# A change to a kernel

A Trainium2 kernel in raw Bass. Each change is traced through the code before it is run; then its result is given, and at the end why.

## The inputs

From the reference program:

~~~python
kernel_name = 'mk_sandwich_d1_jaxref_r8_b5ac5e'
~~~

The reference program's inputs, by name, type and shape:

~~~text
L0_attn_x: float32 [8, 256, 128]
L0_attn_Wq: float32 [128, 128]
L0_attn_bq: float32 [128]
L0_attn_Wk: float32 [128, 128]
L0_attn_bk: float32 [128]
L0_attn_Wv: float32 [128, 128]
L0_attn_bv: float32 [128]
L0_attn_q_conv: float32 [128, 4]
L0_attn_k_conv: float32 [128, 4]
L0_attn_v_conv: float32 [128, 4]
L0_attn_Wa: float32 [128, 16]
L0_attn_ba: float32 [16]
L0_attn_Wb: float32 [128, 16]
L0_attn_bb: float32 [16]
L0_attn_Wg: float32 [128, 128]
L0_attn_bg: float32 [128]
L0_attn_gn_scale: float32 [128]
L0_attn_gn_bias: float32 [128]
L0_attn_Wo: float32 [128, 128]
L0_attn_bo: float32 [128]
L0_ffn_norm_weight: float32 [128]
L0_ffn_router_weight: float32 [8, 128]
L0_ffn_gate_up_weight: float32 [8, 704, 128]
L0_ffn_down_weight: float32 [8, 128, 352]
L0_ffn_residual_alpha: float32 []
~~~

## The kernel

This version passes the check below. Parts that the changes do not touch are left out, as marked.

~~~python
import concourse.bass as bass
from concourse import mybir
from contextlib import ExitStack
F32 = mybir.dt.float32
ALU = mybir.AluOpType
ACT = mybir.ActivationFunctionType
AX = mybir.AxisListType
P = 128
B, S = 8, 256
H, D = 16, 8
NE, HID = 8, 352
C = 8
NH = 2
SH = S // NH
CH = SH // C
NC = S // C
T = B * S // P
G = 4
TG = T // G
N = TG * P
KW = 4
PAD = S + KW - 1
LN_EPS, GN_EPS, RMS_EPS, QK_EPS = 1e-5, 1e-5, 1e-6, 1e-6
HC = [(0, 128), (128, 128), (256, 96)]
NLOW = C * (C - 1) // 2
LOW = [sum(C - 1 - k for k in range(i)) for i in range(C)]
DB = 64
NB = S // DB
CB = DB // C
SLOTS = D + C
RING = 4
DL = D // 2
SLOTS_DVE = [1, 3, 5, 7, 8, 9, 10, 11, 12]
class Steps:
    def __init__(self, eng, sem):
        self.eng, self.sem, self.n = eng, sem, 0
    def step(self, ins):
        ins.then_inc(self.sem, 1)
        self.n = self.n + 1
    def link(self, ins):
        self.step(ins)
        self.eng.wait_ge(self.sem, self.n)
    def wait(self):
        self.eng.wait_ge(self.sem, self.n)
def group(g):
    return g // 2, TG * (g % 2)
# ... lines 47 to 65 left out
def products(s):
    return 2 if D <= s < SLOTS - 1 else 1
def build(nc, x, Wq, bq, Wk, bk, Wv, bv, q_conv, k_conv, v_conv, Wa, ba, Wb, bb, Wg, bg,
          gn_scale, gn_bias, Wo, bo, norm_w, router_t, gu_t, down_t, res_alpha, conv_rows, head_mask, batch_mask, out):
    ctx = ExitStack()
    with ctx:
        def sb(name, shape):
            return ctx.enter_context(nc.sbuf_tensor(name, shape, F32))
        def sem(name):
            return ctx.enter_context(nc.semaphore(name))
        qkv_d = nc.dram_tensor("qkv_scratch", [NH, 3, B, P, SH], F32, kind="Internal").ap()
        ab_d = nc.dram_tensor("ab_scratch", [NH, 2, B, H, SH], F32, kind="Internal").ap()
        o_d = nc.dram_tensor("o_scratch", [NB, B, P, DB], F32, kind="Internal").ap()
        w_proj = sb("w_proj", [P, 4, P])
        w_tap = sb("w_tap", [P, 3, KW, P])
        w_ab = sb("w_ab", [P, 2 * H])
        w_o = sb("w_o", [P, P])
# ... lines 83 to 88 left out
        normw_sb = sb("normw_sb", [P, 1])
        alpha_sb = sb("alpha_sb", [P, 1])
        bo_row = sb("bo_row", [1, P])
        ones_row = sb("ones_row", [1, P])
        ident = sb("ident", [P, P])
        h_mask = sb("h_mask", [P, P])
        b_mask = sb("b_mask", [P, B])
        mhalf = sb("mhalf", [P, TG])
# ... lines 97 to 101 left out
        gateT = sb("gateT", [P, B, S])
        qs = sb("qs", [P, 2, 3, TG, P])
# ... lines 104 to 108 left out
        wx = sb("wx", [P, S, D])
        us = sb("us", [P, S, D])
        ring = sb("ring", [P, 2 * RING * C * D * (D + 1)])
        ws = ring[:, :].rearrange("p (c r d e) -> p c r d e", c=2 * RING, r=C, d=D)
        states = sb("states", [P, NC + 1, D * D])
        outer = sb("outer", [P, 2, D * D, C + 1])
        slots_buf = sb("slots_buf", [P, SLOTS * DB * D])
# ... lines 116 to 129 left out
        rms = sb("rms", [P, T])
        gn_part = sb("gn_part", [P, 2, NB])
        gn_s = sb("gn_s", [P, 8])
        gn_rhs = sb("gn_rhs", [P, 2, B])
        gn_ab = sb("gn_ab", [P, 2, B])
        r_a = sb("r_a", [P, T, NE])
        r_b = sb("r_b", [P, T, NE])
        r_one = sb("r_one", [P, T, NE])
        r_two = sb("r_two", [P, T, NE])
        comb = sb("comb", [P, T, NE])
        r_s = sb("r_s", [P, 6, T])
        conv_r = slots_buf[:, 0:3 * KW * P].rearrange("p (w k f) -> p w k f", w=3, k=KW)
        square = ring[:, 0:2 * D * SH]
        kk = ring[:, 0:NLOW * CH * D].rearrange("p (m c e) -> p m c e", m=NLOW, c=CH)
        TMP = (C - 1) * CH * D
# ... lines 145 to 149 left out
        gu_w = raw[:, :, :, :, :].rearrange("p a w d t -> p (a w d t)")[:, 0:NE * 2 * HID].rearrange("p (e n) -> p e n", e=NE)
        down_w = ring[:, 0:NE * 3 * P].rearrange("p (e j n) -> p e j n", e=NE, j=3)
        gT = qn[:, :, :].rearrange("p t d -> p (t d)").rearrange("p (n b t) -> p n b t", n=NB, b=B)
        yT = wx[:, :, :].rearrange("p t d -> p (t d)").rearrange("p (b t) -> p b t", b=B)
        h_all = kn[:, :, :].rearrange("p t d -> p (t d)").rearrange("p (i f) -> p i f", i=T)
        nm_all = us[:, :, :].rearrange("p t d -> p (t d)").rearrange("p (i f) -> p i f", i=T)
        xnT = qn[:, :, :].rearrange("p t d -> p (t d)")
        gated = slots_buf[:, 0:2 * N].rearrange("p (k n) -> p k n", k=2)
        hidden = slots_buf[:, 2 * N:8 * N].rearrange("p (k w n) -> p k w n", k=2, w=3)
        banks = ctx.enter_context(nc.psum_tensor("banks", [P, 8, N], F32))
        x_in = [sem(f"x_in{g}") for g in range(G)]
        w_early, w_in, row_in = sem("w_early"), sem("w_in"), sem("row_in")
        gu_in, down_in = sem("gu_in"), sem("down_in")
# ... lines 163 to 167 left out
        og_out = [sem(f"og_out{n}") for n in range(NB)]
# ... lines 169 to 171 left out
        const_ready, tap_ready, biases_ready = sem("const_ready"), sem("tap_ready"), sem("biases_ready")
        var_ready, rstd_ready = sem("var_ready"), sem("rstd_ready")
        xn_ready, xT_psum, xnT_ready = sem("xn_ready"), sem("xT_psum"), sem("xnT_ready")
# ... lines 175 to 179 left out
        qk_ready, qk_psum, aq_moved = sem("qk_ready"), sem("qk_psum"), sem("aq_moved")
# ... lines 181 to 187 left out
        shift_ready, ln_ready = sem("shift_ready"), sem("ln_ready")
        rms_in, rms_ready = sem("rms_in"), sem("rms_ready")
        logit_psum, exp_in, exp_done = sem("logit_psum"), sem("exp_in"), sem("exp_done")
        gu_psum, gate_done, hid_ready = sem("gu_psum"), sem("gate_done"), sem("hid_ready")
        down_psum, acc_done = sem("down_psum"), sem("acc_done")
        result_ready = sem("result_ready")
        block = ctx.enter_context(nc.Block())
        N_EARLY, N_W, N_ROW = 11, 12, 4
        x_v = x.rearrange("(b h p) f -> h p b f", h=NH, p=P)
        @block.sync
        def _(sp):
            for g in range(G):
                h, b0 = group(g)
                sp.dma_start(x_bh[:, b0:b0 + TG, h, :], x_v[h, :, b0:b0 + TG, :]).then_inc(x_in[g], 16)
                if g == 0:
                    sp.dma_start(conv_r, conv_rows.partition_broadcast(P)).then_inc(w_early, 16)
                    for i, w in enumerate((Wq, Wk, Wv, Wg)):
                        sp.dma_start(w_proj[:, i, :], w).then_inc(w_early, 16)
                    sp.dma_start(w_ab[:, 0:H], Wa).then_inc(w_early, 16)
                    sp.dma_start(w_ab[:, H:2 * H], Wb).then_inc(w_early, 16)
            for g in range(G):
                h, b0 = group(g)
                for w in range(3):
                    sp.wait_ge(silu_ready, 3 * g + w + 1)
                    sp.dma_start(qkv_d[h, w, b0:b0 + TG].rearrange("b p t -> p b t"),
                                 qs[:, g % 2, w, :, :]).then_inc(qs_out[g], 16)
                if g % 2:
                    sp.wait_ge(qs_out[g - 1], 3 * 16)
                    sp.wait_ge(qs_out[g], 3 * 16)
                    for w in (0, 1):
                        sp.dma_start(raw[:, h, w, :, :], qkv_d[h, w].rearrange("b (h d) t -> (b h) d t", h=H)
# ... lines 219 to 221 left out
            sp.wait_ge(u_ready, NH)
            sp.dma_start(gu_w, gu_t).then_inc(gu_in, 16)
            for n in range(NB):
                sp.wait_ge(og_sum, n + 1)
                sp.dma_start(o_d[n].rearrange("b (h d) t -> (b h) d t", h=H), og[:, n]).then_inc(og_out[n], 16)
                if n == NB - 1:
                    for k in range(NB - 1):
                        sp.dma_start(gT[:, k], o_d[k].rearrange("b p t -> p b t")).then_inc(gT_in, 16)
                sp.wait_ge(og_out[n], 16)
            sp.dma_start(gT[:, NB - 1], o_d[NB - 1].rearrange("b p t -> p b t")).then_inc(gT_in, 16)
            for q, (h0, m) in enumerate(HC):
                sp.dma_start(down_w[0:m, :, q, :], down_t[:, h0:h0 + m, :].rearrange("e p n -> p e n")).then_inc(down_in, 16)
            for g in range(G):
                sp.wait_ge(result_ready, g + 1)
                sp.dma_start(out.rearrange("(i p) f -> p i f", p=P)[:, g * TG:(g + 1) * TG, :],
                             x_all[:, g * TG:(g + 1) * TG, :]).then_inc(out_done, 16)
            sp.wait_ge(out_done, G * 16)
        @block.scalar
        def _(act):
# ... lines 241 to 256 left out
            def squares(h):
                act.wait_ge(raw_in[h], 2 * 16)
                if h:
                    act.wait_ge(u_ready, h)
                nc.scalar.activation(square, raw[:, h, 0:2].rearrange("p w d t -> p (w d t)"),
                                     ACT.Square).then_inc(sq_ready, 1)
                act.wait_ge(ss_ready, h + 1)
                nc.scalar.activation(rn[:, :, :], ss[:, :, :], ACT.Sqrt).then_inc(root_ready, 1)
            def move_aq(h):
                act.wait_ge(qk_psum, h + 1)
                nc.scalar.copy(aq_low[:, :, h * CH:(h + 1) * CH],
                               banks[:, 6, 0:NLOW * CH].rearrange("p (m c) -> p m c", m=NLOW)).then_inc(aq_moved, 1)
                nc.scalar.copy(aq_diag[:, :, h * CH:(h + 1) * CH],
                               banks[:, 7, 0:C * CH].rearrange("p (m c) -> p m c", m=C)).then_inc(aq_moved, 1)
# ... lines 271 to 330 left out
            for b in range(B):
                nc.scalar.activation(yT[:, b, :].rearrange("p (n t) -> p n t", n=NB), gT[:, :, b, :], ACT.Identity,
                                     scale=gn_ab[:, 0, b:b + 1], bias=gn_ab[:, 1, b:b + 1]).then_inc(y_aff, 1)
            for g in range(G):
                act.wait_ge(shift_ready, g + 1)
                if g >= 2:
                    act.wait_ge(ln_used, g - 1)
                for j in range(TG):
                    i = g * TG + j
                    nc.scalar.activation(xn[:, g % 2, j, :], banks[:, 4 + g, j * P:(j + 1) * P], ACT.Identity,
                                         scale=rstd[:, i:i + 1], bias=shift[:, i:i + 1]).then_inc(ln_ready, 1)
            for g in range(G):
                act.wait_ge(xT_psum, G + g + 1)
                nc.scalar.activation(xnT[:, g * N:(g + 1) * N], banks[:, g, :], ACT.Copy,
                                     scale=normw_sb[:, 0:1]).then_inc(xnT_ready, 1)
            act.wait_ge(exp_in, 1)
            nc.scalar.activation(r_b[:, :, :], r_a[:, :, :], ACT.Exp).then_inc(exp_done, 1)
            with act.Fori(0, G) as blk:
                for e in range(NE):
                    for j, (_, m) in enumerate(HC):
                        k = 3 * e + j
                        act.wait_ge(gu_psum, blk * 3 * NE + (k + 1))
                        act.wait_ge(hid_ready, blk * 3 * NE + max(k, 1))
                        nc.scalar.activation(gated[0:m, k % 2, :], banks[0:m, 2 * (k % 2), :],
                                             ACT.Silu).then_inc(gate_done, 1)
            for g in range(G):
                act.wait_ge(shift_ready, G + g + 1)
                for j in range(TG):
                    i = g * TG + j
                    nc.scalar.activation(nm_all[:, i, :], h_all[:, i, :], ACT.Identity,
                                         scale=rstd[:, i:i + 1], bias=shift[:, i:i + 1]).then_inc(ln_ready, 1)
        @block.gpsimd
        def _(pool):
# ... lines 364 to 367 left out
            gp.affine_select(out=ident[:, :], in_=ident[:, :], compare_op=ALU.not_equal, fill=1.0, base=0,
                             pattern=[[-1, P]], channel_multiplier=1).then_inc(const_ready, 1)
            gp.memset(x_pad[:, :, 0:KW - 1], 0.0).then_inc(const_ready, 1)
            gp.memset(ones_row[:, :], 1.0).then_inc(const_ready, 1)
            def root(n):
                pool.wait_ge(var_ready, n + 1)
                k = (n % G) * TG
                gp.tensor_tensor(rstd[:, k:k + TG], mv[:, k:k + TG, 1], mhalf[:, :], ALU.pow).then_inc(rstd_ready, 1)
            root(0)
            root(1)
            gp.memset(states[:, 0, 0:D * DL], 0.0).then_inc(scan, 1)
            gp.memset(states[:, 0, D * DL:D * D], 0.0).then_inc(scan, 1)
            gp.iota(ranks[:, :], pattern=[[-1, NE]], base=NE, channel_multiplier=0,
                    allow_small_or_imprecise_dtypes=True).then_inc(const_ready, 1)
            root(2)
            root(3)
            k4 = kn[:, :, :].rearrange("p (c r) e -> p r c e", r=C)
            q4 = qn[:, :, :].rearrange("p (c r) e -> p r c e", r=C)
            for h in range(NH):
                c0, c1 = h * CH, (h + 1) * CH
                pool.wait_ge(ab_out[h], 32)
                pool.dma_start(ab_bh[:, h, :, :], ab_d[h].rearrange("k b h t -> (b h) k t")).then_inc(ab_in[h], 16)
                pool.wait_ge(ab_in[h], 16)
                al = ab_bh[:, h, 0, :].rearrange("p (c r) -> p r c", r=C)
                for i in range(C - 1):
                    own.step(gp.tensor_copy(dec[:, LOW[i], c0:c1], al[:, i + 1, :]))
                own.step(gp.tensor_copy(gc[:, 0, c0:c1], al[:, 0, :]))
                own.wait()
                for i in range(C - 3, -1, -1):
                    n = C - 2 - i
# ... lines 398 to 430 left out
            for n in range(NB):
                pool.wait_ge(scan, 8 * CB * (n + 1) + 2)
                for s in range(SLOTS):
# ... lines 434 to 437 left out
                    out_product(gp, slots, s, n, qn, states, us, aq_low, aq_diag, slots_pool)
            pool.wait_ge(gn_var, 1)
            gp.tensor_tensor(gn_s[:, 4:5], gn_s[:, 3:4], mhalf[:, 0:1], ALU.pow).then_inc(gn_rstd, 1)
            for g in range(G):
                root(G + g)
            for g in range(G):
                root(2 * G + g)
            for g in range(G):
                pool.wait_ge(rms_in, g + 1)
                k = g * TG
                gp.tensor_tensor(rms[:, k:k + TG], rms[:, k:k + TG], mhalf[:, :], ALU.pow).then_inc(rms_ready, 1)
            for g in range(G):
                root(3 * G + g)
        @block.vector
        def _(dve):
            own = Steps(dve, vec)
            v = nc.vector
            roots = [0]
            def statistics(g, src):
                for j in range(TG):
                    own.step(v.bn_stats(stats[:, g * TG + j, :], src(j)))
                own.wait()
                for j in range(TG):
                    own.step(v.bn_aggr(mv[:, g * TG + j, :], stats[:, g * TG + j, :]))
                own.wait()
                k = slice(g * TG, (g + 1) * TG)
                v.tensor_scalar(mv[:, k, 1], mv[:, k, 1], LN_EPS, None, ALU.add).then_inc(var_ready, 1)
            def await_root():
                roots[0] += 1
                dve.wait_ge(rstd_ready, roots[0])
            def scale_shift(g):
                await_root()
                k = slice(g * TG, (g + 1) * TG)
                v.scalar_tensor_tensor(shift[:, k], mv[:, k, 0], -1.0, rstd[:, k], ALU.mult, ALU.mult).then_inc(shift_ready, 1)
# ... lines 472 to 487 left out
            def ln_in(g):
                h, b0 = group(g)
                k = g * TG
                dve.wait_ge(x_in[g], 16)
                statistics(g, lambda j: x_bh[:, b0 + j, h, :])
                await_root()
                if g >= 2:
                    dve.wait_ge(xT_psum, g - 1)
                for j in range(TG):
                    v.tensor_scalar(xn[:, g % 2, j, :], x_bh[:, b0 + j, h, :], mv[:, k + j, 0:1], rstd[:, k + j:k + j + 1],
                                    ALU.subtract, ALU.mult).then_inc(xn_ready, 1)
            def edges(g):
                for w in range(3):
                    dve.wait_ge(proj_psum, 5 * g + w + 1)
                    for t in range(KW - 1):
                        col = banks[:, 1 + w, :].rearrange("p (b t) -> p b t", b=TG)[:, :, t]
                        v.tensor_scalar(col, col, conv_b[:, w, KW - 2 - t:KW - 1 - t], None,
                                        ALU.subtract).then_inc(edge_ready, 1)
# ... lines 506 to 635 left out
            for g in range(G):
# ... lines 637 to 639 left out
                own.link(v.scalar_tensor_tensor(rms[:, k], mv[:, k, 1], -LN_EPS, rms[:, k], ALU.add, ALU.mult))
                v.tensor_scalar(rms[:, k], rms[:, k], RMS_EPS, None, ALU.add).then_inc(rms_in, 1)
                for j in range(TG):
                    i = g * TG + j
                    own.step(v.tensor_scalar(h_all[:, i, :], x_all[:, i, :], mv[:, i, 0:1], rstd[:, i:i + 1],
                                             ALU.subtract, ALU.mult))
            own.wait()
            for g in range(G):
                dve.wait_ge(rms_ready, g + 1)
                for j in range(TG):
                    i = g * TG + j
                    v.tensor_scalar(nm_all[:, i, :], h_all[:, i, :], rms[:, i:i + 1], None, ALU.mult).then_inc(xn_ready, 1)
            dve.wait_ge(logit_psum, 1)
            dve.wait_ge(const_ready, 4)
            lg = banks[:, 4, 0:T * NE].rearrange("p (i e) -> p i e", e=NE)
            bc = lambda k: r_s[:, k, :].unsqueeze(2).broadcast_to([P, T, NE])
            own.link(v.tensor_reduce(r_s[:, 0, :], lg, AX.X, ALU.max))
            v.tensor_tensor(r_a[:, :, :], lg, bc(0), ALU.subtract).then_inc(exp_in, 1)
            dve.wait_ge(exp_done, 1)
            own.link(v.tensor_reduce(r_s[:, 1, :], r_b[:, :, :], AX.X, ALU.add))
            own.link(v.reciprocal(r_s[:, 1, :], r_s[:, 1, :]))
            own.link(v.tensor_tensor(r_b[:, :, :], r_b[:, :, :], bc(1), ALU.mult))
            for one, k in ((r_one, 2), (r_two, 3)):
                own.link(v.tensor_reduce(r_s[:, k, :], r_b[:, :, :], AX.X, ALU.max))
                own.link(v.tensor_tensor(r_a[:, :, :], r_b[:, :, :], bc(k), ALU.is_equal))
                own.link(v.tensor_tensor(r_a[:, :, :], r_a[:, :, :],
                                         ranks[:, :].unsqueeze(1).broadcast_to([P, T, NE]), ALU.mult))
                own.link(v.tensor_reduce(r_s[:, 4, :], r_a[:, :, :], AX.X, ALU.max))
                own.link(v.tensor_tensor(one[:, :, :], r_a[:, :, :], bc(4), ALU.is_equal))
                if k == 2:
                    own.link(v.scalar_tensor_tensor(r_b[:, :, :], one[:, :, :], -2.0, r_b[:, :, :], ALU.mult, ALU.add))
            own.link(v.tensor_tensor(r_s[:, 4, :], r_s[:, 2, :], r_s[:, 3, :], ALU.add))
# ... lines 672 to 674 left out
            for k in (2, 3):
                own.step(v.tensor_tensor(r_s[:, k, :], r_s[:, k, :], r_s[:, 4, :], ALU.mult))
            own.wait()
            own.step(v.tensor_tensor(r_one[:, :, :], r_one[:, :, :], bc(2), ALU.mult))
            own.link(v.tensor_tensor(r_two[:, :, :], r_two[:, :, :], bc(3), ALU.mult))
            v.tensor_tensor(comb[:, :, :], r_one[:, :, :], r_two[:, :, :], ALU.add).then_inc(acc_done, 1)
            dve.wait_ge(acc_done, 1)
            v.memset(r_a[:, :, :], 0.0).then_inc(hid_ready, 1)
            with dve.Fori(0, G) as blk:
                def accumulate(e):
                    dve.wait_ge(down_psum, blk * NE + (e + 1))
                    for j in range(TG):
                        acc = h_all[:, bass.ds(blk * TG + j, 1), :].rearrange("p a f -> p (a f)")
                        ins = v.scalar_tensor_tensor(
                            acc, banks[:, 4 + e % 2, j * P:(j + 1) * P],
                            comb[:, bass.ds(blk * TG + j, 1), e], acc, ALU.mult, ALU.add)
                        ins.then_inc(acc_done, 1)
                for e in range(NE):
                    for j, (_, m) in enumerate(HC):
                        k = 3 * e + j
                        dve.wait_ge(gate_done, blk * 3 * NE + (k + 1))
                        v.tensor_tensor(hidden[0:m, e % 2, j, :], gated[0:m, k % 2, :],
                                        banks[0:m, 2 * (k % 2) + 1, :], ALU.mult).then_inc(hid_ready, 1)
                    if e >= 1:
                        accumulate(e - 1)
                        dve.wait_ge(acc_done, blk * NE * TG + (e * TG + 1))
                accumulate(NE - 1)
                dve.wait_ge(acc_done, blk * NE * TG + (NE * TG + 1))
            for g in range(G):
                statistics(g, lambda j: h_all[:, g * TG + j, :])
                if g:
                    scale_shift(g - 1)
            scale_shift(G - 1)
            for g in range(G):
                tl = slice(g * TG, (g + 1) * TG)
                dve.wait_ge(ln_ready, (G + g + 1) * TG)
                v.tensor_tensor(x_all[:, tl, :], x_all[:, tl, :], nm_all[:, tl, :], ALU.add).then_inc(result_ready, 1)
        @block.tensor
        def _(pe):
            mm = nc.tensor.matmul
            pe.wait_ge(const_ready, 3)
            def transpose(g):
                pe.wait_ge(xn_ready, (g + 1) * TG)
                if g:
                    pe.wait_ge(xnT_ready, g)
                for j in range(TG):
                    ins = nc.tensor.transpose(banks[:, 0, j * P:(j + 1) * P], xn[:, g % 2, j, :], ident[:, :])
                ins.then_inc(xT_psum, 1)
            def sum_qk(h):
                pe.wait_ge(qk_ready, C * (h + 1))
                if h:
                    pe.wait_ge(aq_moved, 2 * h)
                for m0, m1, bank in ((0, NLOW, 6), (NLOW, NLOW + C, 7)):
                    for e in range(D):
                        ins = mm(banks[:, bank, 0:(m1 - m0) * CH], ident[:, :], qk[:, m0:m1, :, e],
                                 start=(e == 0), stop=(e == D - 1))
                ins.then_inc(qk_psum, 1)
# ... lines 732 to 775 left out
            for g in range(G):
                for j in range(TG):
                    i = g * TG + j
                    pe.wait_ge(y_ready, i // NH + 1)
                    dst = banks[:, 4 + g, j * P:(j + 1) * P]
                    mm(dst, yT[:, i // NH, (i % NH) * P:(i % NH + 1) * P], w_o[:, :], start=True, stop=False)
                    ins = mm(dst, ones_row[:, :], bo_row[:, :], start=False, stop=True)
                ins.then_inc(wo_psum, 1)
            for g in range(G):
                pe.wait_ge(xn_ready, (G + g + 1) * TG)
                for j in range(TG):
                    ins = nc.tensor.transpose(banks[:, g, j * P:(j + 1) * P], nm_all[:, g * TG + j, :], ident[:, :])
                ins.then_inc(xT_psum, 1)
            pe.wait_ge(xnT_ready, 2 * G)
            for i in range(T):
                ins = mm(banks[:, 4, i * NE:(i + 1) * NE], xnT[:, i * P:(i + 1) * P], w_router[:, :], start=True, stop=True)
            ins.then_inc(logit_psum, 1)
            pe.wait_ge(gu_in, 16)
            pe.wait_ge(down_in, 48)
            pe.wait_ge(exp_in, 1)
            with pe.Fori(0, G) as blk:
                rhs = xnT[:, bass.ds(blk * N, N)]
                def down(e):
                    pe.wait_ge(hid_ready, blk * 3 * NE + (3 * (e + 1) + 1))
                    pe.wait_ge(acc_done, blk * NE * TG + (max(e - 1, 0) * TG + 1))
                    for j in range(TG):
                        for q, (_, m) in enumerate(HC):
                            ins = mm(banks[:, 4 + e % 2, j * P:(j + 1) * P], hidden[0:m, e % 2, q, j * P:(j + 1) * P],
                                     down_w[0:m, e, q, :], start=(q == 0), stop=(q == 2))
                    ins.then_inc(down_psum, 1)
                for e in range(NE):
                    for j, (h0, m) in enumerate(HC):
                        k = 3 * e + j
                        pe.wait_ge(hid_ready, blk * 3 * NE + max(k, 1))
                        mm(banks[0:m, 2 * (k % 2), :], gu_w[:, e, h0:h0 + m], rhs, start=True, stop=True)
                        mm(banks[0:m, 2 * (k % 2) + 1, :], gu_w[:, e, HID + h0:HID + h0 + m], rhs,
                           start=True, stop=True).then_inc(gu_psum, 1)
                    if e >= 1:
                        down(e - 1)
                down(NE - 1)
_INS = ['L0_attn_x', 'L0_attn_Wq', 'L0_attn_bq', 'L0_attn_Wk', 'L0_attn_bk', 'L0_attn_Wv', 'L0_attn_bv',
        'L0_attn_q_conv', 'L0_attn_k_conv', 'L0_attn_v_conv', 'L0_attn_Wa', 'L0_attn_ba', 'L0_attn_Wb', 'L0_attn_bb',
        'L0_attn_Wg', 'L0_attn_bg', 'L0_attn_gn_scale', 'L0_attn_gn_bias', 'L0_attn_Wo', 'L0_attn_bo',
        'L0_ffn_norm_weight', 'L0_ffn_router_weight', 'L0_ffn_gate_up_weight', 'L0_ffn_down_weight',
        'L0_ffn_residual_alpha']
def kernel(**inputs):
# ... lines 822 to 833 left out
    for name in _INS:
        a = _np.ascontiguousarray(laid[name])
        arrays[f"in_{name}_dram"] = a
        args.append(nc.dram_tensor(f"in_{name}_dram", a.shape, _mybir.dt.from_np(a.dtype), kind="ExternalInput").ap())
# ... lines 838 to 842 left out
    for name, a in masks.items():
        arrays[f"in_{name}_dram"] = a
        args.append(nc.dram_tensor(f"in_{name}_dram", a.shape, _mybir.dt.from_np(a.dtype), kind="ExternalInput").ap())
    res = nc.dram_tensor("out_0_dram", (B * S, P), F32, kind="ExternalOutput").ap()
# ... lines 847 to 850 left out
~~~

## The check

Each version is built for the chip and then run in the instruction-level simulator with its race detector on. The run must end, and the outputs must be finite and agree with the reference within bounds. A version can fail by a data race, a semaphore race, a deadlock, NaN or inf, wrong values, a read of memory that it has not written, or a refusal by the build. The simulator fills memory that was never written with NaN and refuses most reads of bytes that still belong to an earlier tile.

## Change 1, to the kernel above

~~~diff
--- before.py
+++ after.py
@@ -2,6 +2,7 @@
 from concourse import mybir
 from contextlib import ExitStack
 F32 = mybir.dt.float32
+I32 = mybir.dt.int32
 ALU = mybir.AluOpType
 ACT = mybir.ActivationFunctionType
 AX = mybir.AxisListType
@@ -30,6 +31,10 @@
 SLOTS = D + C
 RING = 4
 DL = D // 2
+NT = (B * S * 2 + NE * (P - 1)) // P
+ROW = P + 2
+TPG = 4
+XG = -(-NT // TPG)
 SLOTS_DVE = [1, 3, 5, 7, 8, 9, 10, 11, 12]
 class Steps:
     def __init__(self, eng, sem):
@@ -76,6 +81,8 @@
         qkv_d = nc.dram_tensor("qkv_scratch", [NH, 3, B, P, SH], F32, kind="Internal").ap()
         ab_d = nc.dram_tensor("ab_scratch", [NH, 2, B, H, SH], F32, kind="Internal").ap()
         o_d = nc.dram_tensor("o_scratch", [NB, B, P, DB], F32, kind="Internal").ap()
+        xs_d = nc.dram_tensor("routed_rows", [XG * TPG * P, ROW], F32, kind="Internal").ap()
+        y_d = nc.dram_tensor("expert_rows", [2 * B * S + P, P], F32, kind="Internal").ap()
         w_proj = sb("w_proj", [P, 4, P])
         w_tap = sb("w_tap", [P, 3, KW, P])
         w_ab = sb("w_ab", [P, 2 * H])
@@ -90,6 +97,7 @@
         alpha_sb = sb("alpha_sb", [P, 1])
         bo_row = sb("bo_row", [1, P])
         ones_row = sb("ones_row", [1, P])
+        zeros = sb("zeros", [P, P])
         ident = sb("ident", [P, P])
         h_mask = sb("h_mask", [P, P])
         b_mask = sb("b_mask", [P, B])
@@ -132,11 +140,24 @@
         gn_s = sb("gn_s", [P, 8])
         gn_rhs = sb("gn_rhs", [P, 2, B])
         gn_ab = sb("gn_ab", [P, 2, B])
+        empty = sb("empty", [P, ROW])
+        l_tri = sb("l_tri", [P, P])
+        all_ones = sb("all_ones", [P, 2 * P])
+        tile_no = sb("tile_no", [P, NT + 1])
+        tile_e = sb("tile_e", [P, NT + 1])
+        tile_cmp = sb("tile_cmp", [P, NT + 1, NE])
+        onehot = sb("onehot", [P, NE, T, 2])
+        incl = sb("incl", [P, NE, T, 2])
+        place = sb("place", [P, NE, T, 2])
+        r_e = sb("r_e", [P, 6, NE])
+        slot_f = sb("slot_f", [P, T, 2])
+        slot_i = ctx.enter_context(nc.sbuf_tensor("slot_i", [P, T, 2], I32))
+        tile_ei = ctx.enter_context(nc.sbuf_tensor("tile_ei", [P, NT + 1], I32))
+        meta = sb("meta", [P, XG * TPG, 2])
         r_a = sb("r_a", [P, T, NE])
         r_b = sb("r_b", [P, T, NE])
         r_one = sb("r_one", [P, T, NE])
         r_two = sb("r_two", [P, T, NE])
-        comb = sb("comb", [P, T, NE])
         r_s = sb("r_s", [P, 6, T])
         conv_r = slots_buf[:, 0:3 * KW * P].rearrange("p (w k f) -> p w k f", w=3, k=KW)
         square = ring[:, 0:2 * D * SH]
@@ -152,10 +173,21 @@
         gT = qn[:, :, :].rearrange("p t d -> p (t d)").rearrange("p (n b t) -> p n b t", n=NB, b=B)
         yT = wx[:, :, :].rearrange("p t d -> p (t d)").rearrange("p (b t) -> p b t", b=B)
         h_all = kn[:, :, :].rearrange("p t d -> p (t d)").rearrange("p (i f) -> p i f", i=T)
+        nm = [qs[:, :, :, :, :].rearrange("p a w j t -> p (a w j t)")[:, 0:T * ROW].rearrange("p (i f) -> p i f", i=T),
+              states[:, :, :].rearrange("p c f -> p (c f)")[:, 0:T * ROW].rearrange("p (i f) -> p i f", i=T)]
         nm_all = us[:, :, :].rearrange("p t d -> p (t d)").rearrange("p (i f) -> p i f", i=T)
         xnT = qn[:, :, :].rearrange("p t d -> p (t d)")
-        gated = slots_buf[:, 0:2 * N].rearrange("p (k n) -> p k n", k=2)
-        hidden = slots_buf[:, 2 * N:8 * N].rearrange("p (k w n) -> p k w n", k=2, w=3)
+        GU = 2 * HID
+        o1, o2 = XG * TPG * P, XG * TPG * P + 2 * GU
+        xgT = slots_buf[:, 0:o1]
+        gu_cur = slots_buf[:, o1:o2].rearrange("p (k n) -> p k n", k=2)
+        hidden = slots_buf[:, o2:o2 + 6 * P].rearrange("p (k n) -> p k n", k=2)
+        down_cur = wx[:, :, :].rearrange("p t d -> p (t d)")[:, 0:6 * P].rearrange("p (k j n) -> p k j n", k=2, j=3)
+        y_sb = wx[:, :, :].rearrange("p t d -> p (t d)")[:, 6 * P:8 * P].rearrange("p (k n) -> p k n", k=2)
+        xg = us[:, :, :].rearrange("p t d -> p (t d)")[:, 0:2 * TPG * ROW].rearrange("p (k j f) -> p k j f", k=2, j=TPG)
+        y_in = [m.rearrange("p (j k f) -> p j k f", j=TG, k=2) for m in (
+            gateT[:, :, :].rearrange("p b t -> p (b t)")[:, 0:2 * N], gateT[:, :, :].rearrange("p b t -> p (b t)")[:, 2 * N:4 * N],
+            xnT[:, 0:2 * N], xnT[:, 2 * N:4 * N])]
         banks = ctx.enter_context(nc.psum_tensor("banks", [P, 8, N], F32))
         x_in = [sem(f"x_in{g}") for g in range(G)]
         w_early, w_in, row_in = sem("w_early"), sem("w_in"), sem("row_in")
@@ -188,8 +220,16 @@
         shift_ready, ln_ready = sem("shift_ready"), sem("ln_ready")
         rms_in, rms_ready = sem("rms_in"), sem("rms_ready")
         logit_psum, exp_in, exp_done = sem("logit_psum"), sem("exp_in"), sem("exp_done")
+        empty_ready, rows_clear = sem("empty_ready"), sem("rows_clear")
+        onehot_ready, rank_psum, slot_ready, id_ready = sem("onehot_ready"), sem("rank_psum"), sem("slot_ready"), sem("id_ready")
+        nm_two_ready, weight_ready, sent = sem("nm_two_ready"), sem("weight_ready"), sem("rows_sent")
+        xg_in = [sem(f"xg_in{k}") for k in range(2)]
+        meta_ready, xgT_psum, xgT_ready = sem("meta_ready"), sem("xgT_psum"), sem("xgT_ready")
+        gu_cur_ready, down_cur_ready = sem("gu_cur_ready"), sem("down_cur_ready")
         gu_psum, gate_done, hid_ready = sem("gu_psum"), sem("gate_done"), sem("hid_ready")
-        down_psum, acc_done = sem("down_psum"), sem("acc_done")
+        down_psum, y_sb_ready = sem("down_psum"), sem("y_sb_ready")
+        y_out = [sem(f"y_out{k}") for k in range(2)]
+        y_back = [sem(f"y_back{g}") for g in range(G)]
         result_ready = sem("result_ready")
         block = ctx.enter_context(nc.Block())
         N_EARLY, N_W, N_ROW = 11, 12, 4
@@ -205,6 +245,9 @@
                         sp.dma_start(w_proj[:, i, :], w).then_inc(w_early, 16)
                     sp.dma_start(w_ab[:, 0:H], Wa).then_inc(w_early, 16)
                     sp.dma_start(w_ab[:, H:2 * H], Wb).then_inc(w_early, 16)
+            sp.wait_ge(empty_ready, 3)
+            sp.dma_start(xs_d.rearrange("(j p) f -> p j f", p=P),
+                         empty[:, :].unsqueeze(1).broadcast_to([P, XG * TPG, ROW])).then_inc(rows_clear, 16)
             for g in range(G):
                 h, b0 = group(g)
                 for w in range(3):
@@ -231,6 +274,18 @@
             sp.dma_start(gT[:, NB - 1], o_d[NB - 1].rearrange("b p t -> p b t")).then_inc(gT_in, 16)
             for q, (h0, m) in enumerate(HC):
                 sp.dma_start(down_w[0:m, :, q, :], down_t[:, h0:h0 + m, :].rearrange("e p n -> p e n")).then_inc(down_in, 16)
+            sp.wait_ge(sent, 2 * T * 16)
+            for k in range(XG):
+                if k >= 2:
+                    sp.wait_ge(xgT_psum, k - 1)
+                    sp.wait_ge(meta_ready, k - 1)
+                sp.dma_start(xg[:, k % 2], xs_d.rearrange("(j p) f -> p j f", p=P)[:, k * TPG:(k + 1) * TPG, :]
+                             ).then_inc(xg_in[k % 2], 16)
+            for k in range(2):
+                sp.wait_ge(y_out[k], 16 * ((NT + 1 - k) // 2))
+            for g in range(G):
+                sp.dma_start(y_in[g], y_d[0:2 * B * S, :].rearrange("(i p k) f -> p i k f", p=P, k=2)[:, g * TG:(g + 1) * TG]
+                             ).then_inc(y_back[g], 16)
             for g in range(G):
                 sp.wait_ge(result_ready, g + 1)
                 sp.dma_start(out.rearrange("(i p) f -> p i f", p=P)[:, g * TG:(g + 1) * TG, :],
@@ -340,19 +395,41 @@
                     nc.scalar.activation(xn[:, g % 2, j, :], banks[:, 4 + g, j * P:(j + 1) * P], ACT.Identity,
                                          scale=rstd[:, i:i + 1], bias=shift[:, i:i + 1]).then_inc(ln_ready, 1)
             for g in range(G):
+                tl = slice(g * TG, (g + 1) * TG)
+                act.wait_ge(xn_ready, (G + g + 1) * TG)
+                nc.scalar.copy(nm[1][:, tl, 0:P], nm[0][:, tl, 0:P]).then_inc(nm_two_ready, 1)
                 act.wait_ge(xT_psum, G + g + 1)
                 nc.scalar.activation(xnT[:, g * N:(g + 1) * N], banks[:, g, :], ACT.Copy,
                                      scale=normw_sb[:, 0:1]).then_inc(xnT_ready, 1)
             act.wait_ge(exp_in, 1)
             nc.scalar.activation(r_b[:, :, :], r_a[:, :, :], ACT.Exp).then_inc(exp_done, 1)
-            with act.Fori(0, G) as blk:
-                for e in range(NE):
-                    for j, (_, m) in enumerate(HC):
-                        k = 3 * e + j
-                        act.wait_ge(gu_psum, blk * 3 * NE + (k + 1))
-                        act.wait_ge(hid_ready, blk * 3 * NE + max(k, 1))
-                        nc.scalar.activation(gated[0:m, k % 2, :], banks[0:m, 2 * (k % 2), :],
-                                             ACT.Silu).then_inc(gate_done, 1)
+            for k in range(XG):
+                act.wait_ge(xgT_psum, k + 1)
+                nc.scalar.activation(xgT[:, k * N:(k + 1) * N], banks[:, 7 * (k % 2), :], ACT.Copy,
+                                     scale=normw_sb[:, 0:1]).then_inc(xgT_ready, 1)
+            def gate(j, k, first=False):
+                act.wait_ge(gu_psum, j + 1)
+                if not first:
+                    act.wait_ge(down_psum, j - 1)
+                nc.scalar.activation(hidden[:, k, :], banks[:, 1 + k, 0:3 * P], ACT.Silu).then_inc(gate_done, 1)
+            def result(j, k, sent_rows=None):
+                act.wait_ge(down_psum, j + 1)
+                if sent_rows is not None:
+                    act.wait_ge(y_out[k], sent_rows)
+                nc.scalar.activation(y_sb[:, k, :], banks[:, 5 + k, 0:P], ACT.Copy,
+                                     scale=meta[:, bass.ds(j, 1), 1]).then_inc(y_sb_ready, 1)
+            act.wait_ge(meta_ready, XG)
+            gate(0, 0, True)
+            gate(1, 1, True)
+            result(0, 0)
+            gate(2, 0)
+            result(1, 1)
+            with act.Fori(0, (NT - 3) // 2) as it:
+                gate(it * 2 + 3, 1)
+                result(it * 2 + 2, 0, it * 16 + 16)
+                gate(it * 2 + 4, 0)
+                result(it * 2 + 3, 1, it * 16 + 16)
+            result(NT - 1, 0, 16 * (NT // 2))
             for g in range(G):
                 act.wait_ge(shift_ready, G + g + 1)
                 for j in range(TG):
@@ -369,6 +446,10 @@
                              pattern=[[-1, P]], channel_multiplier=1).then_inc(const_ready, 1)
             gp.memset(x_pad[:, :, 0:KW - 1], 0.0).then_inc(const_ready, 1)
             gp.memset(ones_row[:, :], 1.0).then_inc(const_ready, 1)
+            gp.memset(empty[:, 0:P], 0.0).then_inc(empty_ready, 1)
+            gp.memset(empty[:, P + 1:ROW], 0.0).then_inc(empty_ready, 1)
+            gp.iota(empty[:, P:P + 1].bitcast(I32), pattern=[[0, 1]], base=2 * B * S, channel_multiplier=1
+                    ).then_inc(empty_ready, 1)
             def root(n):
                 pool.wait_ge(var_ready, n + 1)
                 k = (n % G) * TG
@@ -379,8 +460,16 @@
             gp.memset(states[:, 0, D * DL:D * D], 0.0).then_inc(scan, 1)
             gp.iota(ranks[:, :], pattern=[[-1, NE]], base=NE, channel_multiplier=0,
                     allow_small_or_imprecise_dtypes=True).then_inc(const_ready, 1)
+            gp.memset(all_ones[:, :], 1.0).then_inc(const_ready, 1)
+            own.step(gp.memset(zeros[:, :], 0.0))
+            own.step(gp.memset(l_tri[:, :], 1.0))
+            gp.iota(tile_no[:, :], pattern=[[1, NT + 1]], base=0, channel_multiplier=0,
+                    allow_small_or_imprecise_dtypes=True).then_inc(const_ready, 1)
             root(2)
             root(3)
+            own.wait()
+            gp.affine_select(out=l_tri[:, :], in_=l_tri[:, :], compare_op=ALU.is_gt, fill=0.0, base=0,
+                             pattern=[[1, P]], channel_multiplier=-1).then_inc(const_ready, 1)
             k4 = kn[:, :, :].rearrange("p (c r) e -> p r c e", r=C)
             q4 = qn[:, :, :].rearrange("p (c r) e -> p r c e", r=C)
             for h in range(NH):
@@ -446,6 +535,31 @@
                 pool.wait_ge(rms_in, g + 1)
                 k = g * TG
                 gp.tensor_tensor(rms[:, k:k + TG], rms[:, k:k + TG], mhalf[:, :], ALU.pow).then_inc(rms_ready, 1)
+            for k in range(2):
+                pool.wait_ge(og_out[NB - 1], 16)
+                gp.iota(nm[k][:, :, P].bitcast(I32), pattern=[[2 * P, T]], base=k, channel_multiplier=2
+                        ).then_inc(id_ready, 1)
+            pool.wait_ge(rows_clear, 16)
+            pool.wait_ge(xn_ready, 2 * G * TG)
+            pool.wait_ge(nm_two_ready, G)
+            pool.wait_ge(id_ready, 2)
+            pool.wait_ge(weight_ready, 2)
+            pool.wait_ge(slot_ready, 1)
+            for i in range(T):
+                for k in range(2):
+                    gp.indirect_dma_start(
+                        out=xs_d, out_offset=bass.IndirectOffsetOnAxis(ap=slot_i[:, i, k:k + 1], axis=0),
+                        in_=nm[k][:, i, :], in_offset=None).then_inc(sent, 16)
+            for k in range(XG):
+                pool.wait_ge(xg_in[k % 2], 16 * (k // 2 + 1))
+                gp.tensor_copy(meta[:, k * TPG:(k + 1) * TPG, :].bitcast(I32),
+                               xg[:, k % 2, :, P:ROW].bitcast(I32)).then_inc(meta_ready, 1)
+            pool.wait_ge(meta_ready, XG)
+            for j in range(NT):
+                k = j % 2
+                pool.wait_ge(y_sb_ready, j + 1)
+                gp.indirect_dma_start(out=y_d, out_offset=bass.IndirectOffsetOnAxis(ap=meta[:, j, 0:1].bitcast(I32), axis=0),
+                                      in_=y_sb[:, k, :], in_offset=None).then_inc(y_out[k], 16)
             for g in range(G):
                 root(3 * G + g)
         @block.vector
@@ -648,9 +762,9 @@
                 dve.wait_ge(rms_ready, g + 1)
                 for j in range(TG):
                     i = g * TG + j
-                    v.tensor_scalar(nm_all[:, i, :], h_all[:, i, :], rms[:, i:i + 1], None, ALU.mult).then_inc(xn_ready, 1)
+                    v.tensor_scalar(nm[0][:, i, 0:P], h_all[:, i, :], rms[:, i:i + 1], None, ALU.mult).then_inc(xn_ready, 1)
             dve.wait_ge(logit_psum, 1)
-            dve.wait_ge(const_ready, 4)
+            dve.wait_ge(const_ready, 7)
             lg = banks[:, 4, 0:T * NE].rearrange("p (i e) -> p i e", e=NE)
             bc = lambda k: r_s[:, k, :].unsqueeze(2).broadcast_to([P, T, NE])
             own.link(v.tensor_reduce(r_s[:, 0, :], lg, AX.X, ALU.max))
@@ -665,7 +779,10 @@
                 own.link(v.tensor_tensor(r_a[:, :, :], r_a[:, :, :],
                                          ranks[:, :].unsqueeze(1).broadcast_to([P, T, NE]), ALU.mult))
                 own.link(v.tensor_reduce(r_s[:, 4, :], r_a[:, :, :], AX.X, ALU.max))
-                own.link(v.tensor_tensor(one[:, :, :], r_a[:, :, :], bc(4), ALU.is_equal))
+                own.step(v.tensor_tensor(one[:, :, :], r_a[:, :, :], bc(4), ALU.is_equal))
+                v.tensor_tensor(onehot[:, :, :, k - 2].rearrange("p e i -> p i e"), r_a[:, :, :], bc(4),
+                                ALU.is_equal).then_inc(onehot_ready, 1)
+                dve.wait_ge(onehot_ready, k - 1)
                 if k == 2:
                     own.link(v.scalar_tensor_tensor(r_b[:, :, :], one[:, :, :], -2.0, r_b[:, :, :], ALU.mult, ALU.add))
             own.link(v.tensor_tensor(r_s[:, 4, :], r_s[:, 2, :], r_s[:, 3, :], ALU.add))
@@ -675,31 +792,75 @@
             for k in (2, 3):
                 own.step(v.tensor_tensor(r_s[:, k, :], r_s[:, k, :], r_s[:, 4, :], ALU.mult))
             own.wait()
-            own.step(v.tensor_tensor(r_one[:, :, :], r_one[:, :, :], bc(2), ALU.mult))
-            own.link(v.tensor_tensor(r_two[:, :, :], r_two[:, :, :], bc(3), ALU.mult))
-            v.tensor_tensor(comb[:, :, :], r_one[:, :, :], r_two[:, :, :], ALU.add).then_inc(acc_done, 1)
-            dve.wait_ge(acc_done, 1)
-            v.memset(r_a[:, :, :], 0.0).then_inc(hid_ready, 1)
-            with dve.Fori(0, G) as blk:
-                def accumulate(e):
-                    dve.wait_ge(down_psum, blk * NE + (e + 1))
-                    for j in range(TG):
-                        acc = h_all[:, bass.ds(blk * TG + j, 1), :].rearrange("p a f -> p (a f)")
-                        ins = v.scalar_tensor_tensor(
-                            acc, banks[:, 4 + e % 2, j * P:(j + 1) * P],
-                            comb[:, bass.ds(blk * TG + j, 1), e], acc, ALU.mult, ALU.add)
-                        ins.then_inc(acc_done, 1)
-                for e in range(NE):
-                    for j, (_, m) in enumerate(HC):
-                        k = 3 * e + j
-                        dve.wait_ge(gate_done, blk * 3 * NE + (k + 1))
-                        v.tensor_tensor(hidden[0:m, e % 2, j, :], gated[0:m, k % 2, :],
-                                        banks[0:m, 2 * (k % 2) + 1, :], ALU.mult).then_inc(hid_ready, 1)
-                    if e >= 1:
-                        accumulate(e - 1)
-                        dve.wait_ge(acc_done, blk * NE * TG + (e * TG + 1))
-                accumulate(NE - 1)
-                dve.wait_ge(acc_done, blk * NE * TG + (NE * TG + 1))
+            for k in range(2):
+                v.tensor_copy(nm[k][:, :, P + 1], r_s[:, 2 + k, :]).then_inc(weight_ready, 1)
+            flat = lambda a: a[:, :, :, :].rearrange("p e i k -> p (e i k)")
+            dve.wait_ge(rank_psum, 1)
+            prefix, total = banks[:, 5, 0:2 * P], banks[:, 6, 0:2 * P]
+            own.link(v.tensor_tensor_scan(flat(incl), all_ones[:, :], total, 0.0, ALU.mult, ALU.add))
+            own.link(v.tensor_tensor(flat(place), flat(incl), total, ALU.subtract))
+            start, count, tiles, first, shift_e, last = (r_e[:, k, :] for k in range(6))
+            own.step(v.tensor_copy(start, place[:, :, 0, 0]))
+            own.step(v.tensor_tensor(count, incl[:, :, T - 1, 1], place[:, :, 0, 0], ALU.subtract))
+            own.wait()
+            own.step(v.tensor_tensor(flat(place), flat(place), prefix, ALU.add))
+            own.link(v.tensor_scalar(tiles, count, 1.0 / P, (P - 1.0) / P - 0.5 + 0.5 / P, ALU.mult, ALU.add))
+            own.link(v.tensor_scalar(tiles, tiles, 8388608.0, None, ALU.add))
+            own.link(v.tensor_scalar(tiles, tiles, 8388608.0, None, ALU.subtract))
+            own.link(v.tensor_tensor_scan(last, all_ones[:, 0:NE], tiles, 0.0, ALU.mult, ALU.add))
+            own.link(v.tensor_tensor(first, last, tiles, ALU.subtract))
+            own.link(v.scalar_tensor_tensor(shift_e, first, float(P), start, ALU.mult, ALU.subtract))
+            own.link(v.tensor_tensor(place[:, :, :, :].rearrange("p e i k -> p e (i k)"),
+                                     place[:, :, :, :].rearrange("p e i k -> p e (i k)"),
+                                     shift_e.unsqueeze(2).broadcast_to([P, NE, 2 * T]), ALU.add))
+            own.link(v.tensor_tensor(flat(place), flat(place), flat(onehot), ALU.mult))
+            own.link(v.tensor_reduce(slot_f[:, :, :], place[:, :, :, :].rearrange("p e i k -> p i k e"), AX.X, ALU.add))
+            v.tensor_copy(slot_i[:, :, :], slot_f[:, :, :]).then_inc(slot_ready, 1)
+            own.link(v.tensor_tensor(tile_cmp[:, :, :], tile_no[:, :].unsqueeze(2).broadcast_to([P, NT + 1, NE]),
+                                     last.unsqueeze(1).broadcast_to([P, NT + 1, NE]), ALU.is_ge))
+            own.link(v.tensor_reduce(tile_e[:, :], tile_cmp[:, :, :], AX.X, ALU.add))
+            own.link(v.tensor_scalar(tile_e[:, :], tile_e[:, :], NE - 1.0, None, ALU.min))
+            own.link(v.tensor_copy(tile_ei[:, :], tile_e[:, :]))
+            def expert(j):
+                return dve.value_load(tile_ei[0:1, bass.ds(j, 1)], min_val=0, max_val=NE - 1)
+            def copy_gu(j, k, e):
+                v.tensor_scalar(gu_cur[:, k, :], gu_w[:, bass.ds(e, 1), :].rearrange("p a n -> p (a n)"), 1.0, None,
+                                ALU.mult).then_inc(gu_cur_ready, 1)
+            def copy_down(j, k, e):
+                v.tensor_scalar(down_cur[:, k].rearrange("p j n -> p (j n)"),
+                                down_w[:, bass.ds(e, 1)].rearrange("p a j n -> p (a j n)"), 1.0, None,
+                                ALU.mult).then_inc(down_cur_ready, 1)
+            def hide(j, k):
+                dve.wait_ge(gate_done, j + 1)
+                v.tensor_tensor(hidden[:, k, :], hidden[:, k, :], banks[:, 3 + k, 0:3 * P], ALU.mult).then_inc(hid_ready, 1)
+            dve.wait_ge(gu_in, 16)
+            dve.wait_ge(down_in, 48)
+            dve.wait_ge(qk_psum, NH)
+            e0, e1 = expert(0), expert(1)
+            copy_gu(0, 0, e0)
+            copy_down(0, 0, e0)
+            copy_gu(1, 1, e1)
+            hide(0, 0)
+            copy_gu(2, 0, expert(2))
+            copy_down(1, 1, e1)
+            with dve.Fori(0, (NT - 3) // 2) as it:
+                for k in (1, 0):
+                    j = it * 2 + (2 - k)
+                    e_gu, e_down = expert(j + 2), expert(j + 1)
+                    hide(j, k)
+                    copy_gu(j + 2, k, e_gu)
+                    dve.wait_ge(down_psum, j)
+                    copy_down(j + 1, 1 - k, e_down)
+            e_last = expert(NT - 1)
+            hide(NT - 2, 1)
+            dve.wait_ge(down_psum, NT - 2)
+            copy_down(NT - 1, 0, e_last)
+            hide(NT - 1, 0)
+            for g in range(G):
+                tl = slice(g * TG, (g + 1) * TG)
+                dve.wait_ge(y_back[g], 16)
+                for k in range(2):
+                    own.link(v.tensor_tensor(h_all[:, tl, :], h_all[:, tl, :], y_in[g][:, :, k, :], ALU.add))
             for g in range(G):
                 statistics(g, lambda j: h_all[:, g * TG + j, :])
                 if g:
@@ -790,29 +951,52 @@
             for i in range(T):
                 ins = mm(banks[:, 4, i * NE:(i + 1) * NE], xnT[:, i * P:(i + 1) * P], w_router[:, :], start=True, stop=True)
             ins.then_inc(logit_psum, 1)
-            pe.wait_ge(gu_in, 16)
-            pe.wait_ge(down_in, 48)
-            pe.wait_ge(exp_in, 1)
-            with pe.Fori(0, G) as blk:
-                rhs = xnT[:, bass.ds(blk * N, N)]
-                def down(e):
-                    pe.wait_ge(hid_ready, blk * 3 * NE + (3 * (e + 1) + 1))
-                    pe.wait_ge(acc_done, blk * NE * TG + (max(e - 1, 0) * TG + 1))
-                    for j in range(TG):
-                        for q, (_, m) in enumerate(HC):
-                            ins = mm(banks[:, 4 + e % 2, j * P:(j + 1) * P], hidden[0:m, e % 2, q, j * P:(j + 1) * P],
-                                     down_w[0:m, e, q, :], start=(q == 0), stop=(q == 2))
-                    ins.then_inc(down_psum, 1)
-                for e in range(NE):
-                    for j, (h0, m) in enumerate(HC):
-                        k = 3 * e + j
-                        pe.wait_ge(hid_ready, blk * 3 * NE + max(k, 1))
-                        mm(banks[0:m, 2 * (k % 2), :], gu_w[:, e, h0:h0 + m], rhs, start=True, stop=True)
-                        mm(banks[0:m, 2 * (k % 2) + 1, :], gu_w[:, e, HID + h0:HID + h0 + m], rhs,
-                           start=True, stop=True).then_inc(gu_psum, 1)
-                    if e >= 1:
-                        down(e - 1)
-                down(NE - 1)
+            pe.wait_ge(onehot_ready, 2)
+            pe.wait_ge(const_ready, 7)
+            oh = onehot[:, :, :, :].rearrange("p e i k -> p (e i k)")
+            mm(banks[:, 5, 0:2 * P], l_tri[:, :], oh, start=True, stop=True)
+            mm(banks[:, 6, 0:2 * P], all_ones[:, 0:P], oh, start=True, stop=True).then_inc(rank_psum, 1)
+            for k in range(2):
+                for bank in (1 + k, 3 + k):
+                    mm(banks[:, bank, 0:3 * P], zeros[:, :], oh[:, 0:1].broadcast_to([P, 3 * P]), start=True, stop=True)
+            for k in range(XG):
+                pe.wait_ge(xg_in[k % 2], 16 * (k // 2 + 1))
+                if k >= 2:
+                    pe.wait_ge(xgT_ready, k - 1)
+                for j in range(TPG):
+                    ins = nc.tensor.transpose(banks[:, 7 * (k % 2), j * P:(j + 1) * P], xg[:, k % 2, j, 0:P], ident[:, :])
+                ins.then_inc(xgT_psum, 1)
+            pe.wait_ge(xgT_ready, XG)
+            def gate_up(j, k, first=False):
+                pe.wait_ge(gu_cur_ready, j + 1)
+                if not first:
+                    pe.wait_ge(hid_ready, j - 1)
+                rhs = xgT[:, bass.ds(j * P, P)]
+                for bank, at in ((1 + k, 0), (3 + k, HID)):
+                    for q, (h0, m) in enumerate(HC):
+                        ins = mm(banks[0:m, bank, q * P:(q + 1) * P], gu_cur[:, k, at + h0:at + h0 + m], rhs,
+                                 start=True, stop=True)
+                ins.then_inc(gu_psum, 1)
+            def down(j, k, first=False):
+                pe.wait_ge(down_cur_ready, j + 1)
+                pe.wait_ge(hid_ready, j + 1)
+                if not first:
+                    pe.wait_ge(y_sb_ready, j - 1)
+                for q, (_, m) in enumerate(HC):
+                    ins = mm(banks[:, 5 + k, 0:P], hidden[0:m, k, q * P:(q + 1) * P], down_cur[0:m, k, q, :],
+                             start=(q == 0), stop=(q == 2))
+                ins.then_inc(down_psum, 1)
+            gate_up(0, 0, True)
+            gate_up(1, 1, True)
+            down(0, 0, True)
+            gate_up(2, 0)
+            down(1, 1, True)
+            with pe.Fori(0, (NT - 3) // 2) as it:
+                for k in (1, 0):
+                    j = it * 2 + (3 if k else 4)
+                    gate_up(j, k)
+                    down(j - 1, 1 - k)
+            down(NT - 1, 0)
 _INS = ['L0_attn_x', 'L0_attn_Wq', 'L0_attn_bq', 'L0_attn_Wk', 'L0_attn_bk', 'L0_attn_Wv', 'L0_attn_bv',
         'L0_attn_q_conv', 'L0_attn_k_conv', 'L0_attn_v_conv', 'L0_attn_Wa', 'L0_attn_ba', 'L0_attn_Wb', 'L0_attn_bb',
         'L0_attn_Wg', 'L0_attn_bg', 'L0_attn_gn_scale', 'L0_attn_gn_bias', 'L0_attn_Wo', 'L0_attn_bo',
~~~

### Trace

1. Hunks in order.
   - Constants: `I32`; `NT` = (4096 + 8·127)//128 = 39 (NE taken as 8); `ROW` = 130; `XG` = 10.
   - DRAM `xs_d` [5120, 130] and `y_d` [4224, 128].
   - SBUF `zeros`, `empty`, `l_tri`, `all_ones`, `tile_*`, `onehot`, `incl`, `place`, `r_e`, `slot_*`, `meta`; `comb` goes.
   - Views: `nm[0]` on `qs`, `nm[1]` on `states`; `nm_all` on `us` stays; `xgT`, `gu_cur`, `hidden` on `slots_buf`; `down_cur`, `y_sb` on `wx`; `xg` on `us`; `y_in` on `gateT` and `xnT`.
   - Semaphores: new ones for rows, ranks, tiles and return; `acc_done` goes.
   - Sync: clear of `xs_d`, loads of `xg`, loads of `y_in`.
   - Scalar: `nm[1]` copy, `xgT`, `gate`, `result`.
   - GpSimd: constants, ids, scatter, `meta`, scatter to `y_d`.
   - Vector: normalized rows go to `nm[0]`; one-hots, ranks, slots, expert copies, `hide`, final adds.
   - Tensor, from the router matmul's context onward: rank matmuls, zeroing, `xg` transposes, `gate_up`, `down`.

2. View sizes. `qs` has 2·3·4·128 = 3072 floats and `states` 33·64 = 2112; each `nm` needs 16·130 = 2080. `slots_buf` has 16·64·8 = 8192; the last view ends at 5120 + 1408 + 768 = 7296. `wx` has 2048 and 1024 are used; `xg` uses 1040 of `us`'s 2048. All fit. New SBUF is roughly 8 KiB per partition less 512 B of `comb`; the base total cannot be formed from the printed lines.

3. Constants. `const_ready` reaches 4 with `ranks`, then `all_ones` makes 5, `tile_no` 6 and the `l_tri` select 7. `zeros` and the `l_tri` memset are stepped on `own`, and `own.wait()` stands before the select, so count 7 also covers `zeros`. `pe.wait_ge(const_ready, 7)` precedes its use. `m - p > 0` keeps 1, so `l_tri` gives a strict prefix over partitions, as ranking needs.

4. Who writes the rows under each moved name? The Vector engine formerly wrote `nm_all[:, i, :]` and now writes
   `v.tensor_scalar(nm[0][:, i, 0:P], h_all[:, i, :], rms[:, i:i + 1], None, ALU.mult).then_inc(xn_ready, 1)`.
   The readers of that data need to follow. Scalar's `nc.scalar.copy(nm[1][:, tl, 0:P], nm[0][:, tl, 0:P])` waits `xn_ready` (G+g+1)·TG and reads the new place. The scatter reads `nm[k]`. The third reader is the Tensor loop after the output projection:
   `pe.wait_ge(xn_ready, (G + g + 1) * TG)` and `nc.tensor.transpose(banks[:, g, j * P:(j + 1) * P], nm_all[:, g * TG + j, :], ident[:, :])`.
   The Tensor hunk begins later, at `for i in range(T):` with the router matmul, so this line is unchanged. Its wait still counts the `nm[0]` writes, but its operand does not name them.

5. What does `nm_all` hold then? It is still `us[:, :, :]...rearrange("p (i f) -> p i f", i=T)`. The only printed write under that name is Scalar's final `nm_all[:, i, :]`, after `shift_ready` G+g+1, much later. `xg` also lies on `us`, but its loads wait for `sent`, which needs `slot_ready`, which needs the logits. At the transpose, `us` therefore still has the scan's u values. Its writers are in left-out lines, but `out_product(gp, slots, s, n, qn, states, us, ...)` reads it in the earlier passing phase, so it holds written, presumably finite data. The read is neither of unwritten memory nor visibly unordered.

6. Consequence, followed with g = 0, j = 0: bank 0 columns 0..127 receive the transpose of `us` floats 0..127 instead of token tile 0's normalized rows. Scalar scales it by `normw_sb` into `xnT[:, 0:N]`; the router matmul forms `lg` from it; max, `Exp`, the top two and the weights `r_s[:, 2:4]` follow. At g = 3 the tail of `us` does the same for tokens 1536..2047. Both the expert choice and the weights of every token come from unrelated numbers. The expert inputs themselves come correctly from `nm[0]`/`nm[1]` through `xs_d`. The result is a wrong mixture.

7. Could wrong logits end the run otherwise? Softmax subtracts the row maximum, so `Exp` stays finite. `ranks` breaks ties to exactly one one-hot per choice, and the -2.0 removes the first before the second. Each token makes two entries whatever the logits, so at most 39 tiles are used and slots stay under 4992 < 5120. Ids stay under 4224. No index leaves its tensor.

8. One-hot wait: `one` is only stepped, then `onehot` is issued and `onehot_ready` k-1 is waited for. The Trainium skill's PSUM page says the Vector queue is strict FIFO, and its Vector page that a semaphore or an intervening op removes the stale read; the `r_b` update has both in front of it. Bank 4 is zeroed only after `onehot_ready` 2, which lies behind both reads of `lg`.

9. Tile pipeline. The loop runs 18 trips. First trip: `gate(3, 1)`, `result(2, 0, 16)`; tile 0 was the one prior use of `y_sb` 0. Middle trip it = 9: `result(20, 0, 160)`; prior even tiles 0..18 number ten. Last trip it = 17: gates 37 and 38, results 36 and 37; then `result(38, 0, 304)`, with 19 prior even tiles. Sync's final waits are 16·20 and 16·19, equal to the totals. Copy of `gu_cur` j+2 follows `hide(j)`, which needs `gate_done` j+1 and so `gu_psum` j+1. `copy_down(j + 1, 1 - k)` waits `down_psum` j, so `down(j-1)` has finished with that slot. `gate_up(j)` waits `hid_ready` j-1, which frees both of its banks. No cycle shows.

10. DMA counts. `xs_d` rows are cleared before the scatter by `rows_clear` 16, and `sent` is waited for only at its total 512. Each `xg_in[k % 2]` has one DMA at a time because of `xgT_psum` and `meta_ready` k-1. Padding rows of consecutive tiles may write the same dummy row 4096+p of `y_d` with both DMAs in flight; those rows are never read (`y_d[0:2 * B * S, :]`). Whether the detector resolves such indirect rows is not shown, so this is only a possible earlier complaint.

11. `meta` copies weights as int32 on GpSimd. Were they to pass through fp32, as the skill says of that engine's ordinary path, ids below 2^24 stay exact and a weight would lose only about 4e-6 relative. The 96-row chunks read zeros written by `zeros` matmuls into banks 1 to 4.

12. Weighing: the transpose of `nm_all` from stale `us` is certain on every schedule and leads to finite but wrong routing for all tokens. The dummy-row overlap is only possible. The forecast is wrong values at the comparison.

Verdict before the run: it gives wrong values (chance of passing: 4 in 100).

### Result

The version failed with a data race.

~~~text
RaceCondition: Single-core race (core 0)
WRITE(expert_rows) without proper synchronization with prior op WRITE(expert_rows) that updates y_out0 to 304, but this WRITE only waited on y_out0 >= 288. Both are SDMA packets (numbered per (queue, engine) ring, over the whole run, in the order their producers registered them): prior is packet #70 on SWDGE queue 0 (qPoolDynamic) engine 8; current is packet #71 on SWDGE queue 0 (qPoolDynamic) engine 8: same ring (engine 8), but no packet from #70 up to (not including) #71 carries DMB or WB, and a bit on the later packet itself orders nothing before it. Remedy: DMB or WB on the earlier packet  [cut]
Prior Instruction I-1171 :  PL DMACopy out=[dt.float32@expert_rows_set:[[128, 4224], [1, 128]]] in=[dt.float32@wx_set+768:[[2048, 128], [1, 128]], dt.int32@meta_set+72:[[80, 128], [1, 1]], R[Pool_last_index_1169]] queue=qPoolDynamic mode=Copy oob_is_err=True cce_op=AluOpType.bypass single_packet=False ant_dge_precooked=False  update:S[y_out0]+=16
Current Instruction I-1175 :  PL DMACopy out=[dt.float32@expert_rows_set:[[128, 4224], [1, 128]]] in=[dt.float32@wx_set+896:[[2048, 128], [1, 128]], dt.int32@meta_set+74:[[80, 128], [1, 1]], R[Pool_last_index_1173]] queue=qPoolDynamic mode=Copy oob_is_err=True cce_op=AluOpType.bypass single_packet=False ant_dge_precooked=False  update:S[y_out1]+=16
~~~

## Trying a fix

Step 10 found it: prior `meta`+72 is tile 36, current `meta`+74 is tile 37, both likely padded to row 4096+p. Tile 36 raises `y_out0` to 304; tile 37 has only 288. It needs the preceding scatter's full count. Step 4's stale transpose also needs `nm[0]`.

~~~diff
--- before.py
+++ after.py
@@ -559,4 +559,6 @@
                 k = j % 2
                 pool.wait_ge(y_sb_ready, j + 1)
+                if j:
+                    pool.wait_ge(y_out[1 - k], 16 * ((j + 1) // 2))
                 gp.indirect_dma_start(out=y_d, out_offset=bass.IndirectOffsetOnAxis(ap=meta[:, j, 0:1].bitcast(I32), axis=0),
                                       in_=y_sb[:, k, :], in_offset=None).then_inc(y_out[k], 16)
@@ -946,5 +948,5 @@
                 pe.wait_ge(xn_ready, (G + g + 1) * TG)
                 for j in range(TG):
-                    ins = nc.tensor.transpose(banks[:, g, j * P:(j + 1) * P], nm_all[:, g * TG + j, :], ident[:, :])
+                    ins = nc.tensor.transpose(banks[:, g, j * P:(j + 1) * P], nm[0][:, g * TG + j, 0:P], ident[:, :])
                 ins.then_inc(xT_psum, 1)
             pe.wait_ge(xnT_ready, 2 * G)
~~~

Tile 37 now waits for `y_out[0]` at 16·19 = 304, and tile 38 for `y_out[1]` at 16·19, so every scatter lands before the next is issued. Each count is reached by scatters already issued, so no deadlock appears. The transpose now reads the rows that `xn_ready` counts, so routing should be right. Remaining risk: a fault in the returned rows or final sums, which the race hid. Chance of passing: 86 in 100.

The patched version passed the check.

The run confirms that the two edits together pass; neither was tested alone, and the patched version was not run on a chip. The waits cure the overlap but order more than needed: every scatter to `y_d` waits for the previous one, even between tiles without padding, so the change's overlap of two scatters is given up. Separate dump rows for even and odd tiles in `y_d` would also part neighbours.

## Why change 1 failed

Two writes on one ring have no order from queue position; the Trainium skill's DMA page names the completion semaphore as the ordering. Before the change, `accumulate` added into `h_all` on Vector's own queue, with no scatter. The second rule: when rows move to another buffer, each reader's operand must follow, for `xn_ready` counts writes, not places.

On a chip this overlap should do no harm (not run): only `y_d[0:2 * B * S, :]` is read back, so the contested rows are discarded. Only the checker objects.

The trace in hindsight. Step 10 found the overlap, but set it aside as only possible, noting that "those rows are never read" and that "Whether the detector resolves such indirect rows is not shown". The message names tiles 36 and 37 although tiles 0 and 1 had no wait between their scatters either, which suggests that the detector tells the rows apart. The check fails on unordered accesses, read back or not. Step 12 ranked the overlap behind a value comparison that comes after the run.

Counting tiles would have shown it unless 38 or 39 tiles are used: 4096 entries fill at least 32 tiles of `NT` = 39. With at most 37 used, tiles 37 and 38 are both all padding; with 38, the last used tile's padding, if any, meets tile 38. How many were used is not printed.

Steps 4 to 6 describe a real second fault: the router transpose still reads `nm_all`. The patched version reads `nm[0][:, g * TG + j, 0:P]`. The wrong values were never reached: the race ended the first run, and no run tested that edit alone.

To carry over. When padding entries of a scatter share a dump row, check that a completion wait orders each pair of DMAs able to hit it, even if the row is never read: the race check fails on the writes, before any output comparison.
